# A change to a kernel

A Trainium2 kernel in raw Bass. Each change is traced through the code before it is run; then its result is given, and at the end why.

## The inputs

From the reference program:

~~~python
kernel_name = 'mk_seq_postln_d1_jaxref_r8_1c47c1'
_drawn_inputs = setup_inputs
def setup_inputs(seed: int=0):
    np.random.seed(seed)
    _w = jnp.asarray
    def _L0_attn_setup():
        import jax, jax.numpy as jnp
        import numpy as np
        NUM_HEADS = 16
        WINDOW_SIZE = 32
        key = jax.random.key(seed)
        ks = jax.random.split(key, 5)
        B, S, H = (2, 256, 128)
        scale = 0.02
        return {'x': jax.random.normal(ks[0], (B, S, H), dtype=jnp.float32), 'Wq': jax.random.normal(ks[1], (H, H), dtype=jnp.float32) * scale, 'bq': jnp.zeros((H,), dtype=jnp.float32), 'Wk': jax.random.normal(ks[2], (H, H), dtype=jnp.float32) * scale, 'bk': jnp.zeros((H,), dtype=jnp.float32), 'Wv': jax.random.normal(ks[3], (H, H), dtype=jnp.float32) * scale, 'bv': jnp.zeros((H,), dtype=jnp.float32), 'Wo': jax.random.normal(ks[4], (H, H), dtype=jnp.float32) * scale, 'bo': jnp.zeros((H,), dtype=jnp.float32)}
    _L0_attn_in = _L0_attn_setup()
    def _L0_ffn_setup():
        import jax, jax.numpy as jnp
        import numpy as np
        D = 128
        H = 512
        E = 8
        TOPK = 2
        CAP_F = 1.25
        key = jax.random.key(seed)
        ks = jax.random.split(key, 6)
        sc = 0.02
        return {'x': jax.random.normal(ks[0], (4, 256, D), jnp.float32), 'Wg': jax.random.normal(ks[1], (D, E), jnp.float32) * sc, 'bg': jnp.zeros((E,), jnp.float32), 'W1': jax.random.normal(ks[2], (E, D, H), jnp.float32) * sc, 'W2': jax.random.normal(ks[3], (E, D, H), jnp.float32) * sc, 'W3': jax.random.normal(ks[4], (E, H, D), jnp.float32) * sc}
    _L0_ffn_in = _L0_ffn_setup()
    _d = {'L0_attn_x': _L0_attn_in['x'], 'L0_attn_Wq': _L0_attn_in['Wq'], 'L0_attn_bq': _L0_attn_in['bq'], 'L0_attn_Wk': _L0_attn_in['Wk'], 'L0_attn_bk': _L0_attn_in['bk'], 'L0_attn_Wv': _L0_attn_in['Wv'], 'L0_attn_bv': _L0_attn_in['bv'], 'L0_attn_Wo': _L0_attn_in['Wo'], 'L0_attn_bo': _L0_attn_in['bo'], 'L0_ffn_Wg': _L0_ffn_in['Wg'], 'L0_ffn_bg': _L0_ffn_in['bg'], 'L0_ffn_W1': _L0_ffn_in['W1'], 'L0_ffn_W2': _L0_ffn_in['W2'], 'L0_ffn_W3': _L0_ffn_in['W3']}
    _x0 = _d['L0_attn_x']
    _d['L0_attn_x'] = jax.random.normal(jax.random.fold_in(jax.random.key(seed), 1), (4, 512, 128), dtype=_x0.dtype)
    del _x0
    return _d
def setup_inputs(seed=0):
    import zlib
    import numpy as np
    out = dict(_drawn_inputs(seed))
    spreads = {'L0_attn_bq': (0.0, 0.8),
     'L0_attn_bk': (0.0, 0.8),
     'L0_attn_bv': (0.0, 0.379),
     'L0_attn_bo': (0.0, 0.1),
     'L0_ffn_bg': (0.0, 0.8)}
    factors = {'L0_attn_Wq': 8.0,
     'L0_attn_Wk': 8.0,
     'L0_attn_Wv': 6.36,
     'L0_ffn_Wg': 8.0,
     'L0_ffn_W1': 8.0,
     'L0_ffn_W2': 8.0,
     'L0_ffn_W3': 8.0}
    for name, (base, spread) in spreads.items():
        noise = np.random.default_rng([zlib.crc32(name.encode()), seed]).standard_normal(out[name].shape)
        drawn = base * np.exp(spread * noise) if base else spread * noise
        out[name] = jnp.asarray(drawn.astype(out[name].dtype))
    for name, factor in factors.items():
        out[name] = (out[name] * factor).astype(out[name].dtype)
    return out
~~~

## The kernel

This version passes the check below. Parts that the changes do not touch are left out, as marked.

~~~python
from contextlib import ExitStack
import numpy as np
import concourse.bass as bass
from concourse import mybir
ALU = mybir.AluOpType
ACT = mybir.ActivationFunctionType
AX = mybir.AxisListType.X
F32 = mybir.dt.float32
F32R = mybir.dt.float32r
FP16 = mybir.dt.float16
BF16 = mybir.dt.bfloat16
I32 = mybir.dt.int32
P = 128
B, S, D = 4, 512, 128
T = B * S
NT = T // P
NH, HD = 16, 8
HG, NG = 4, 4
HALF = 16
QB, KW = 32, 64
UB = 8
UT = UB * QB
NU = T // UT
PAIRS = [(0, 2), (1, 3), (4, 6), (5, 7)]
SP = S + 2 * HALF
NTERM = 3
KR = NTERM * HG * HD
OC = 2 * HG * HD + 2
E, H, CAP = 8, 512, 320
HC = H // P
# ... lines 31 to 37 stand in the diff
SCALE = float(HD) ** -0.5
EPS = 1e-5
def constants():
# ... lines 41 to 50 left out
    half = np.zeros((P, 4 * P + QB + (S // QB) * KW), np.uint16)
# ... lines 52 to 58 left out
    for half in range(2):
        for i, pair in enumerate(PAIRS):
# ... lines 61 to 82 left out
def layer_kernel(nc, x, w_proj, b_rows, W1, W2, W3, c_half, c_aux, c_f32, c_disp, out):
    x_d = x.rearrange("b (t p) d -> b p t d", p=P)
    out_d = out.rearrange("b (t p) d -> b p t d", p=P)
    disp = nc.dram_tensor("dispatched", [E * CAP + 2 * T, ROW], F32).ap()
# ... lines 87 to 97 stand in the diff
            return ctx.enter_context(nc.semaphore(name))
        def sb(name, shape, dt, c=ctx):
            return c.enter_context(nc.sbuf_tensor(name, shape, dt))
        def ps(name, dt=F32):
            return ctx.enter_context(nc.psum_tensor(name, [P, 512], dt))
        w_hi = sb("w_hi", [P, E, 3 * H], F32R)
# ... lines 104 to 110 stand in the diff
        mv = sb("mv", [P, 4, 2], F32)
        vareps = sb("vareps", [P, 4], F32)
        rstd = sb("rstd", [P, 4], F32)
        mhalf = sb("mhalf", [P, 4], F32)
        shift = sb("shift", [P, 4], F32)
        actx = ExitStack()
        x_sb = sb("x_sb", [P, NT, D], F32, actx)
        xT_hi = sb("xT_hi", [P, 2, SP], FP16, actx)
        xT_lo = sb("xT_lo", [P, 2, SP], FP16, actx)
        wp_hi = sb("wp_hi", [P, 4, D], FP16, actx)
        wp_lo = sb("wp_lo", [P, 4, D], FP16, actx)
# ... lines 122 to 124 left out
        wg, bias = w_proj_sb[:, 4 * D:4 * D + E], w_proj_sb[:, 4 * D + E:4 * D + E + 3]
# ... lines 126 to 130 left out
        p32 = sb("p32", [P, 2, 512], F32, actx)
        p_hi = sb("p_hi", [P, 2, 512], FP16, actx)
        p_lo = sb("p_lo", [P, 2, 512], FP16, actx)
        o32 = sb("o32", [P, 2, NG * 64], F32, actx)
        o_hi = sb("o_hi", [P, 4, 2, P], FP16, actx)
        o_lo = sb("o_lo", [P, 4, 2, P], FP16, actx)
        rden = sb("rden", [P, NG, 2], F32, actx)
        rmask = sb("rmask", [P, NG, 2, HG], F32, actx)
        nmax = sb("nmax", [P, 2, UB * NG], F32, actx)
        nmax2 = sb("nmax2", [P, 2, UB * NG], BF16, actx)
        mT = sb("mT", [96, 2, P], BF16, actx)
        at_hi = sb("at_hi", [P, UT], FP16, actx)
        at_lo = sb("at_lo", [P, UT], FP16, actx)
        res = sb("res", [P, 2, D], F32, actx)
        x2T = sb("x2T", [P, S], F32, actx)
        half = sb("half", [P, 4 * P + QB + (S // QB) * KW], BF16, actx)
        identb, tri, onehot = half[:, 0:P], half[:, P:2 * P], half[0:QB, 2 * P:3 * P]
        merge = half[:, 3 * P:3 * P + QB].bitcast(FP16)
        mask = half[0:QB, 3 * P + QB:3 * P + QB + (S // QB) * KW].rearrange("j (b k) -> j b k", k=KW)
        aux = sb("aux", [96, 2, 4, NG, P], BF16, actx)
        ones = sb("ones", [P, P], BF16, actx)
# ... lines 152 to 157 left out
        label = sb("label", [P, TR, E], BF16, actx)
        seq = sb("seq", [P, TR, E], F32, actx)
        base = sb("base", [P, E], F32, actx)
        slot = sb("slot", [P, 2, TR], F32, actx)
        flat = sb("flat", [P, 2, TR], F32, actx)
        valid = sb("valid", [P, 2, TR], F32, actx)
# ... lines 164 to 170 stand in the diff
        xe = sb("xe", [P, 4, 3, ROW], F32, ectx)
        xeT_hi = sb("xeT_hi", [P, 2, CAP], F32R, ectx)
# ... lines 173 to 184 left out
        s_bank = [ps("s_bank0"), ps("s_bank1")]
        t_bank = [ps("t_bank0"), ps("t_bank1")]
        o_bank = [ps("o_bank0"), ps("o_bank1")]
        m_bank = [ps("m_bank0"), ps("m_bank1")]
        def mb(use):
            return m_bank[spare[use] % 2]
        def count(*use):
            return spare[use] + 1
        x_in = [sem(f"x_in{b}") for b in range(B)]
        wp_in, consts_in, aux_in, rows_in = map(sem, ("wp_in", "consts_in", "aux_in", "rows_in"))
        mT_rows, ret_rows = sem("mT_rows"), sem("ret_rows")
        zeroed, dram_set = sem("zeroed"), sem("dram_set")
        wp_split_hi, wp_split = sem("wp_split_hi"), sem("wp_split")
        spare_filled, spare_free = sem("spare_filled"), sem("spare_free")
# ... lines 199 to 202 left out
        qx_ve, qx_act, qx_gp = sem("qx_ve"), sem("qx_act"), sem("qx_gp")
        vx_hi_done = sem("vx_hi_done")
        s_filled, s_maxed = sem("s_filled"), sem("s_maxed")
        nmax_hi, nmax_split = sem("nmax_hi"), sem("nmax_split")
        t_filled, p32_done, p_hi_done, p_lo_done = map(sem, ("t_filled", "p32_done", "p_hi_done", "p_lo_done"))
        o_filled, o32_done, o_hi_done, o_lo_done = map(sem, ("o_filled", "o32_done", "o_hi_done", "o_lo_done"))
        at_hi_done = sem("at_hi_done")
        bo_added = sem("bo_added")
        var_done, rstd_done, x2_done, x2b_done = map(sem, ("var_done", "rstd_done", "x2_done", "x2b_done"))
        gap_done, egap_done, label_done = map(sem, ("gap_done", "egap_done", "label_done"))
        slot_done, index_done, rows_done, x2a_rows = map(sem, ("slot_done", "index_done", "rows_done", "x2a_rows"))
        sent = [sem(f"sent{i}") for i in range(len(GROUPS))]
        w_in = [sem(f"w_in{i}") for i in range(3)]
        w_hi_done, w_split = sem("w_hi_done"), sem("w_split")
# ... lines 217 to 226 left out
        def expand_wait(engine, u, half):
            engine.wait_ge(q3_in, 16 * NTERM * (u // 2 + 1))
            if u >= 2:
                engine.wait_ge(t_filled, 4 * (u - 2) + 2 * half + 2)
        def expand_aps(u, half, h):
            first = (u % 2) * UB + 4 * half
            src = q3[:, :, first * QB:(first + 4) * QB].rearrange("p g (b q) -> p g b q", q=QB)
            return src, qx[:, u % 2, :, 4 * half:4 * half + 4, h * QB:(h + 1) * QB]
# ... lines 235 to 238 left out
        def _(sp):
# ... lines 240 to 263 left out
            def w_load(n):
                e, part = divmod(n, 3)
                if n >= 3:
                    sp.wait_ge(w_split, n - 2)
                dst, src = w_raw[:, n % 3, :], (W1, W2, W3)[part][e]
                if part == 2:
                    dst, src = dst.rearrange("p (c d) -> p c d", c=HC), src.rearrange("(c p) d -> p c d", p=P)
                sp.dma_start(dst, src).then_inc(w_in[part], 16)
# ... lines 272 to 275 left out
            sp.dma_start(aux[:].rearrange("p a b c d -> p (a b c d)"), c_aux.bitcast(BF16)).then_inc(aux_in, 16)
            sp.dma_start(rows[:], b_rows.partition_broadcast(P)).then_inc(rows_in, 16)
            sp.dma_start(disp[0:E * CAP, :], c_disp).then_inc(dram_set, 16)
# ... lines 279 to 289 stand in the diff
                    parts_read(b, 0)
            for e in range(E):
                if e == 0:
                    for i, (_, n) in enumerate(GROUPS):
                        sp.wait_ge(sent[i], 16 * 2 * n)
# ... lines 295 to 308 left out
        def _(gp):
# ... lines 310 to 330 left out
            def w_split_third(n):
                e, part = divmod(n, 3)
                gp.wait_ge(w_in[part], 16 * (e + 1))
                cols = slice(part * H, (part + 1) * H)
                gp.wait_ge(w_hi_done, n + 1)
                gp.tensor_tensor(w_lo[:, e, cols], w_raw[:, n % 3, :], w_hi[:, e, cols].bitcast(F32),
                                 ALU.subtract).then_inc(w_split, 1)
            def o_low(n):
                j = n % 4
                gp.wait_ge(o_hi_done, n + 1)
                gp.tensor_tensor(o_lo[:, j].rearrange("p s (g c) -> p s g c", g=NG),
                                 o32[:, n % 2, :].rearrange("p (g s c) -> p s g c", g=NG, s=2),
                                 o_hi[:, j].rearrange("p s (g c) -> p s g c", g=NG),
                                 ALU.subtract).then_inc(o_lo_done, 1)
            steps = [1]
            def link(ins):
                steps[0] += 1
# ... lines 348 to 360 stand in the diff
                link(gp.tensor_scalar(f, pos[:, :, 0:n], -float(CAP), float(E * CAP), ALU.mult, ALU.add))
                link(gp.tensor_tensor(f, f, sl, ALU.add))
                link(gp.tensor_tensor(f, f, table(SM_FLAT), ALU.subtract))
# ... lines 364 to 371 stand in the diff
                gp.wait_ge(index_done, i + 1)
                gp.wait_ge(rows_done, i + 1)
# ... lines 374 to 384 stand in the diff
                gp.tensor_tensor(xb, xb, rows[:, 0:D].unsqueeze(1).to_broadcast([P, TR, D]), ALU.add).then_inc(bo_added, 1)
            expand(0, 0)
# ... lines 387 to 412 stand in the diff
                for j in range(3):
                    n = P if j < 2 else 64
                    gp.indirect_dma_start(
                        back, bass.IndirectOffsetOnAxis(ap=ret[0:n, e % 4, j:j + 1], axis=0),
                        ye[0:n, e % 2, j, :], None).then_inc(returned[e % 2], 16)
            for b in range(B + 1):
                if b < B:
                    gp.wait_ge(y_in[b], 32)
                    gp.tensor_tensor(y01[:, b, 0], y01[:, b, 0], y01[:, b, 1], ALU.add).then_inc(y_sum, 1)
# ... lines 422 to 429 left out
        def _(act):
            def o_high(n):
                act.wait_ge(o32_done, n + 1)
                if n % 4 == 0 and n >= 4:
                    act.wait_ge(spare_filled, count("AT", n // 4 - 1))
                act.activation(o_hi[:, n % 4].rearrange("p s (g c) -> p s g c", g=NG),
                               o32[:, n % 2, :].rearrange("p (g s c) -> p s g c", g=NG, s=2), ACT.Copy).then_inc(o_hi_done, 1)
            def prepare(what, i):
# ... lines 438 to 440 left out
                if what in "qk":
# ... lines 442 to 445 left out
                    act.activation(qk_hi[:, c, :], mb((what, i))[:, :], ACT.Identity,
                                   bias=bias[:, c:c + 1]).then_inc(qk_hi_done, 1)
                if what == "V":
                    act.wait_ge(spare_filled, count(what, i))
                    v = mb((what, i))[:, :].rearrange("p (a c) -> p a c", c=32)
                    act.activation(vx_hi[0:64, i % 2, :, 0:32], v[0:64], ACT.Copy).then_inc(vx_hi_done, 1)
                    act.activation(vx_hi[64:128, i % 2, :, 32:64], v[64:128], ACT.Copy).then_inc(vx_hi_done, 1)
            def expand(u, half):
                expand_wait(act, u, half)
                src, dst = expand_aps(u, half, 2)
                act.activation(dst, src, ACT.Copy, scale=small[0:KR, SM_ROW + 2:SM_ROW + 3]).then_inc(qx_act, 1)
            act.wait_ge(wp_in, 16)
            act.activation(wp_hi[:].rearrange("p a b -> p (a b)"), w_proj_sb[:, 0:4 * D], ACT.Copy).then_inc(wp_split_hi, 1)
            act.wait_ge(consts_in, 32)
            act.wait_ge(zeroed, 19)
            for what in ("xT", "q", "k"):
# ... lines 462 to 507 stand in the diff
            def expert_out(e):
                act.wait_ge(w3_done, HC * (e + 1))
                if e >= 2:
                    act.wait_ge(yb_filled, e - 1)
                act.activation(yT[:, e % 2, :], o_bank[e % 2][:, 0:CAP], ACT.Copy).then_inc(yT_done, 1)
# ... lines 513 to 537 left out
        def _(ve):
            steps = [0]
            def link(ins):
                steps[0] += 1
                ins.then_inc(chain, 1)
                ve.wait_ge(chain, steps[0])
# ... lines 544 to 564 left out
            def expand(u, half):
                expand_wait(ve, u, half)
                for h in range(2):
                    src, dst = expand_aps(u, half, h)
                    ve.tensor_scalar(dst, src, small[0:KR, SM_ROW + h:SM_ROW + h + 1], None, ALU.mult).then_inc(qx_ve, 1)
            def low_p(n):
                ve.wait_ge(p_hi_done, n + 1)
                if n >= 2:
                    ve.wait_ge(o_filled, n - 1)
                ve.tensor_tensor(p_lo[:, n % 2, :], p32[:, n % 2, :], p_hi[:, n % 2, :],
                                 ALU.subtract).then_inc(p_lo_done, 1)
            def normalise_first(n):
                ve.wait_ge(o_filled, n + 1)
                o = o_bank[n % 2][:, 0:NG * OC].rearrange("p (g c) -> p g c", g=NG)
                steps[0] += 1
                ve.reciprocal(rden[:], o[:, :, 64:66]).then_inc(chain, 1)
            def normalise(n):
                ve.wait_ge(chain, steps[0])
                o = o_bank[n % 2][:, 0:NG * OC].rearrange("p (g c) -> p g c", g=NG)
                link(ve.tensor_tensor(rmask[:], rden[:].unsqueeze(3).to_broadcast([P, NG, 2, HG]),
                                      small[:, SM_HEAD:SM_HEAD + HG].unsqueeze(1).unsqueeze(1).to_broadcast([P, NG, 2, HG]),
                                      ALU.mult))
                if n >= 2:
                    ve.wait_ge(o_lo_done, n - 1)
                ve.tensor_tensor(o32[:, n % 2, :].rearrange("p (g a c) -> p g a c", g=NG, a=8),
                                 o[:, :, 0:64].rearrange("p g (a c) -> p g a c", a=8),
                                 rmask[:].rearrange("p g s h -> p g (s h)").unsqueeze(3).to_broadcast([P, NG, 8, HD]),
                                 ALU.mult).then_inc(o32_done, 1)
            def route(i):
# ... lines 594 to 600 left out
                ve.tensor_tensor(g, mb(("LG", i))[:, 0:n * E].rearrange("p (t e) -> p t e", e=E),
                                 rows[:, D:D + E].unsqueeze(1).to_broadcast([P, n, E]), ALU.add).then_inc(spare_free, 1)
                ve.wait_ge(spare_free, count("LG", i))
                rev = small[:, SM_REV:SM_REV + E].unsqueeze(1).to_broadcast([P, n, E])
                for k in range(2):
# ... lines 606 to 610 left out
                    if k == 0:
                        link(ve.scalar_tensor_tensor(out=g, in0=pick[:, 0, 0:n], scalar=-3.0e38, in1=g,
                                                     op0=ALU.mult, op1=ALU.add))
                ve.tensor_tensor(label[:, 0:n], pick[:, 0, 0:n], pick[:, 1, 0:n], ALU.add).then_inc(label_done, 1)
# ... lines 615 to 621 stand in the diff
                link(ve.tensor_tensor(seq[:, 0:n], m[:, 0:n * E].rearrange("p (t e) -> p t e", e=E),
                                      base[:].unsqueeze(1).to_broadcast([P, n, E]), ALU.add))
                ve.tensor_tensor(base[:], m[:, TR * E:TR * E + E], base[:], ALU.add).then_inc(spare_free, 1)
# ... lines 625 to 631 left out
                ve.wait_ge(egap_done, i + 1)
                if i == 0:
                    ve.wait_ge(x2a_rows, 1)
                ve.wait_ge(x2b_done, i + 1)
                link(ve.tensor_scalar(wgt[:, 0, 0:n], egap[:, 0:n], 1.0, None, ALU.add))
                xa, xb = x2a[:, first:first + n, D], x2b[:, off:off + n, D]
                link(ve.reciprocal(xa, wgt[:, 0, 0:n]))
                ve.tensor_tensor(xb, xa, egap[:, 0:n], ALU.mult).then_inc(rows_done, 1)
            for what in ("xT", "q", "k"):
# ... lines 641 to 706 stand in the diff
                                 ALU.subtract).then_inc(xeT_split, 1)
                if e >= 4:
                    ve.wait_ge(returned[e % 2], 48 * ((e - 4) // 2 + 1))
                ve.wait_ge(xe_in[e % 4], 32 * (e // 4 + 1))
                ve.tensor_copy(ret[:, e % 4, 0:2], xe[:, e % 4, 0:2, D + 1]).then_inc(ret_done, 1)
                ve.tensor_copy(ret[0:64, e % 4, 2:3], xe[0:64, e % 4, 2, D + 1:D + 2]).then_inc(ret_done, 1)
# ... lines 713 to 750 left out
        def _(pe):
            def spare_bank(use):
                if spare[use] >= 2:
                    pe.wait_ge(spare_free, spare[use] - 1)
                return mb(use)
# ... lines 756 to 793 left out
            def output(n):
                u, j = divmod(n, 4)
                pe.wait_ge(p_lo_done, n + 1)
                if j == 0:
                    pe.wait_ge(spare_free, count("V", u))
                if n >= 2:
                    pe.wait_ge(o32_done, n - 1)
                for g in range(NG):
                    o = o_bank[n % 2][:, g * OC:(g + 1) * OC]
                    hi, lo = p_hi[:, n % 2, g * P:(g + 1) * P], p_lo[:, n % 2, g * P:(g + 1) * P]
                    pe.matmul(o, hi, vx_hi[:, u % 2, j * NG + g, :], start=True, stop=False)
                    pe.matmul(o, hi, vx_lo[:, u % 2, j * NG + g, :], start=False, stop=False)
                    mm = pe.matmul(o, lo, vx_hi[:, u % 2, j * NG + g, :], start=False, stop=True)
                mm.then_inc(o_filled, 1)
            def prepare(what, i):
# ... lines 809 to 813 left out
                if what in "qk":
# ... lines 815 to 821 left out
                    mm = pe.matmul(m[:, :], wp_lo[:, c, :], xh, start=False, stop=True)
                if what == "V":
                    for k, (first, _) in enumerate(PAIRS):
# ... lines 825 to 829 left out
                        mm = pe.matmul(o, xl, wp_hi[:, 2, :], start=False, stop=True)
                mm.then_inc(spare_filled, 1)
            pe.wait_ge(consts_in, 32)
# ... lines 833 to 895 stand in the diff
                    pe.wait_ge(spare_free, len(spare))
                if e >= 1:
                    pe.wait_ge(xeT_split, e)
                for j in range(3):
                    n = P if j < 2 else 64
                    mm = pe.transpose(m_bank[0][:, j * P:j * P + n], xe[0:n, e % 4, j, 0:D], f32c[0:n, 0:n])
                mm.then_inc(xeT_filled, 1)
            def up(m):
# ... lines 904 to 911 stand in the diff
                for bank, first in ((s_bank[m % 2], 0), (t_bank[m % 2], H)):
                    cols = slice(first + c * P, first + (c + 1) * P)
                    pe.matmul(bank[:, 0:CAP], w_hi[:, e, cols], xh, start=True, stop=False)
                    pe.matmul(bank[:, 0:CAP], w_hi[:, e, cols], xl, start=False, stop=False)
                    mm = pe.matmul(bank[:, 0:CAP], w_lo[:, e, cols], xh, start=False, stop=True)
                mm.then_inc(ab_filled, 1)
            def down(m):
# ... lines 919 to 922 left out
                cols = slice(2 * H + c * P, 2 * H + (c + 1) * P)
# ... lines 924 to 928 left out
            def expert_back(e):
# ... lines 930 to 932 left out
                for j in range(3):
                    n = P if j < 2 else 64
                    mm = pe.transpose(m_bank[1][0:n, j * D:(j + 1) * D], yT[:, e % 2, j * P:j * P + n], ident)
                mm.then_inc(yb_filled, 1)
            expert_in(0)
            for m in range(HC * E + LAG + 1):
# ... lines 939 to 941 left out
                    expert_in(m // HC + 1)
                if LAG <= m < HC * E + LAG:
# ... lines 944 to 972 stand in the diff
    from concourse.bass_utils import run_bass_kernel_spmd
    nc = bacc.Bacc("TRN2", target_bir_lowering=False, num_devices=1)
    biases = [np.asarray(v).reshape(D, 1) for v in (L0_attn_bq, L0_attn_bk, L0_attn_bv)]
# ... lines 976 to 991 left out
~~~

## The check

Each version is built for the chip and then run in the instruction-level simulator with its race detector on. The run must end, and the outputs must be finite and agree with the reference within bounds. A version can fail by a data race, a semaphore race, a deadlock, NaN or inf, wrong values, a read of memory that it has not written, or a refusal by the build. The simulator fills memory that was never written with NaN and refuses most reads of bytes that still belong to an earlier tile. The race detector takes semaphore waits and drains, with what follows from them, as order. Queue order serves between TensorE's matmuls and transposes, except in the row-tile case below; on another engine it does not order a compute instruction's write after an earlier compute instruction's read, whatever the distance. It also counts as data races, when nothing orders them, two engines on one PSUM bank and 32-partition quadrant, reads included; two matmuls from different row tiles of one tiling mode into one bank and quadrant; and two Pool instructions in which different Q7 cores both read or both write the same 16 partitions, the cores being counted from each operand's start partition. A wait on an engine's compute instruction covers its earlier compute instructions. Most reads of SBUF or PSUM bytes last written under another tensor's name are refused, padding included.

## Change 1, to the kernel above

~~~diff
--- before.py
+++ after.py
@@ -31,7 +31,10 @@
 ROW = D + 2
 TR = S // P
 GROUPS = [(0, 4), (4, 4), (8, 4), (12, 2), (14, 2)]
-ROUNDS = NU + 3
+SPU = 4
+LAG_K, LAG_O, LAG_H = 4, 5, 6
+STEPS = SPU * (NU + 3)
+RING = 8
 SM_HEAD, SM_ROW, SM_REV, SM_TOK, SM_DUMP, SM_FLAT, SM = 0, 4, 8, 16, 32, 64, 96
 LAG = 3
 BIG = -1.0e30
@@ -87,11 +90,8 @@
     back = nc.dram_tensor("returned", [2 * T + E * CAP, D], F32).ap()
     parts = nc.dram_tensor("qk_parts", [B, 2, 2, P, S], FP16).ap()
     order = [("xT", 0), ("q", 0), ("k", 0)]
-    for u in range(ROUNDS):
-        for j in range(4):
-            order += [use for use in after_step(u, j) if use[0] in PSUM_USES]
-        if u < NU:
-            order += [("mT", u)]
+    for s in range(STEPS):
+        order += [use for use in after_step(s) if use[0] in PSUM_USES]
     spare = {use: n for n, use in enumerate(order)}
     with ExitStack() as ctx:
         def sem(name):
@@ -104,7 +104,7 @@
         w_lo = sb("w_lo", [P, E, 3 * H], F32R)
         w_raw = sb("w_raw", [P, 3, H], F32)
         x2a = sb("x2a", [P, NT, ROW], F32)
-        x2b = sb("x2b", [P, TR, ROW], F32)
+        x2b = sb("x2b", [P, RING, ROW], F32)
         f32c = sb("f32c", [P, P + SM], F32)
         ident, small = f32c[:, 0:P], f32c[:, P:P + SM]
         stats = sb("stats", [P, 4, 6], F32)
@@ -164,7 +164,7 @@
         gap = sb("gap", [P, TR], F32, actx)
         egap = sb("egap", [P, TR], F32, actx)
         wgt = sb("wgt", [P, 2, TR], F32, actx)
-        index = sb("index", [P, 2, TR], I32, actx)
+        index = sb("index", [P, 2, RING], I32, actx)
         zero = sb("zero", [P, D], F32, actx)
         actx.close()
         ectx = ExitStack()
@@ -279,11 +279,10 @@
             sp.wait_ge(zeroed, 1)
             sp.dma_start(back[0:2 * T, :].rearrange("(p r) d -> p r d", p=P),
                          zero[:].unsqueeze(1).to_broadcast([P, 2 * T // P, D])).then_inc(dram_set, 16)
-            for u in range(NU):
-                for i in range(3):
-                    w_load(3 * u + i)
-                b = u // 2 + 1
-                if u % 2 == 0 and b < B:
+            for n in range(3 * E):
+                w_load(n)
+                if n % 4 == 2 and n // 4 + 1 < B:
+                    b = n // 4 + 1
                     parts_write(b, 0)
                     parts_write(b, 1)
                     parts_read(b, 1)
@@ -348,13 +347,12 @@
                 ins.then_inc(gp_chain, 1)
                 gp.wait_ge(gp_chain, steps[0])
             def expand(u, half):
-                if u < NU:
-                    expand_wait(gp, u, half)
-                    src, dst = expand_aps(u, half, 3)
-                    gp.tensor_scalar(dst, src, small[0:KR, SM_ROW + 3:SM_ROW + 4], 1.0, ALU.mult, ALU.mult).then_inc(qx_gp, 1)
-            def send(i):
+                expand_wait(gp, u, half)
+                src, dst = expand_aps(u, half, 3)
+                gp.tensor_scalar(dst, src, small[0:KR, SM_ROW + 3:SM_ROW + 4], 1.0, ALU.mult, ALU.mult).then_inc(qx_gp, 1)
+            def send_indices(i):
                 first, n = GROUPS[i]
-                off = first % TR
+                off = first % RING
                 f, v, sl, ix = flat[:, :, 0:n], valid[:, :, 0:n], slot[:, :, 0:n], index[:, :, off:off + n]
                 table = lambda at: small[:, at:at + 2 * NT].rearrange("p (k t) -> p k t", k=2)[:, :, first:first + n]
                 gp.wait_ge(slot_done, i + 1)
@@ -364,8 +362,8 @@
                 link(gp.tensor_scalar(v, sl, float(CAP), 1.0, ALU.is_le, ALU.mult))
                 link(gp.tensor_tensor(f, f, v, ALU.mult))
                 link(gp.tensor_tensor(f, f, table(SM_DUMP), ALU.add))
-                if i >= 1 and off == 0:
-                    gp.wait_ge(sent[i - 1], 16 * 2 * GROUPS[i - 1][1])
+                if first >= RING:
+                    gp.wait_ge(sent[first // TR - 2], 16 * 2 * TR)
                 link(gp.tensor_copy(ix, f))
                 gp.tensor_scalar(x2b[:, off:off + n, D + 1], small[:, SM_TOK + first:SM_TOK + first + n], float(T), 1.0,
                                  ALU.add, ALU.mult).then_inc(index_done, 1)
@@ -374,11 +372,12 @@
                 gp.wait_ge(x2b_done, i + 1)
                 if i == 0:
                     gp.wait_ge(dram_set, 32)
-                for t in range(n):
-                    for k in range(2):
-                        gp.indirect_dma_start(
-                            disp, bass.IndirectOffsetOnAxis(ap=index[:, k, off + t:off + t + 1], axis=0),
-                            x2a[:, first + t, :] if k == 0 else x2b[:, off + t, :], None).then_inc(sent[i], 16)
+            def send(i, t, k):
+                first = GROUPS[i][0]
+                off = first % RING + t
+                gp.indirect_dma_start(
+                    disp, bass.IndirectOffsetOnAxis(ap=index[:, k, off:off + 1], axis=0),
+                    x2a[:, first + t, :] if k == 0 else x2b[:, off, :], None).then_inc(sent[i], 16)
             def add_bias(b):
                 gp.wait_ge(spare_filled, count("xT", b))
                 xb = x_sb[:, b * TR:(b + 1) * TR, :]
@@ -387,26 +386,27 @@
             expand(0, 1)
             gp.wait_ge(rows_in, 16)
             add_bias(0)
-            for u in range(ROUNDS):
-                for j in range(4):
-                    if 1 <= u <= NU and j < 3:
-                        w_split_third(3 * (u - 1) + j)
-                    if 1 <= u <= NU and j >= 1:
-                        o_low(4 * (u - 1) + j - 1)
-                    if j == 2 and u + 1 < NU:
-                        expand(u + 1, 0)
-                    for what, i in after_step(u, j):
-                        if what == "WO":
-                            gp.wait_ge(var_done, i + 1)
-                            gp.tensor_tensor(rstd[:, 0:2], vareps[:, 0:2], mhalf[:, 0:2], ALU.pow).then_inc(rstd_done, 1)
-                        if what == "q":
-                            add_bias(i)
-                        if what == "RK":
-                            send(i)
-                if 1 <= u <= NU:
-                    o_low(4 * (u - 1) + 3)
-                if u + 1 < NU:
-                    expand(u + 1, 1)
+            to_send = []
+            for s in range(STEPS):
+                if 0 <= s - LAG_H < SPU * NU:
+                    o_low(s - LAG_H)
+                for what, i in after_step(s - 1):
+                    if what == "WO":
+                        gp.wait_ge(var_done, i + 1)
+                        gp.tensor_tensor(rstd[:, 0:2], vareps[:, 0:2], mhalf[:, 0:2], ALU.pow).then_inc(rstd_done, 1)
+                    if what == "q":
+                        add_bias(i)
+                    if what == "RK":
+                        send_indices(i)
+                        to_send += [(i, t, k) for t in range(GROUPS[i][1]) for k in range(2)]
+                if split_in(s) is not None:
+                    w_split_third(split_in(s))
+                if s < SPU * (NU - 1) and s % SPU >= 2:
+                    expand(s // SPU + 1, s % SPU - 2)
+                now = 1 if s < SPU * (NU + 1) else 2 if s < STEPS - 5 else len(to_send)
+                for tile in to_send[:now]:
+                    send(*tile)
+                to_send = to_send[now:]
             for e in range(E):
                 gp.wait_ge(ye_done, 3 * (e + 1))
                 gp.wait_ge(ret_done, 2 * (e + 1))
@@ -462,46 +462,42 @@
                 prepare(what, 0)
             expand(0, 0)
             expand(0, 1)
-            for u in range(ROUNDS):
-                for j in range(4):
-                    if 1 <= u <= NU:
-                        n = 4 * (u - 1) + j
-                        act.wait_ge(t_filled, n + 1)
-                        if n >= 2:
-                            act.wait_ge(p_lo_done, n - 1)
-                            act.wait_ge(o_filled, n - 1)
-                        act.activation(p32[:, n % 2, :], t_bank[n % 2][:, :], ACT.Exp, scale=SCALE).then_inc(p32_done, 1)
-                        act.activation(p_hi[:, n % 2, :], t_bank[n % 2][:, :], ACT.Exp, scale=SCALE).then_inc(p_hi_done, 1)
-                        if j >= 1:
-                            o_high(n - 1)
-                        if j < 3:
-                            w = 3 * (u - 1) + j
-                            act.wait_ge(w_in[w % 3], 16 * (w // 3 + 1))
-                            act.activation(w_hi[:, w // 3, (w % 3) * H:(w % 3 + 1) * H], w_raw[:, w % 3, :],
-                                           ACT.Copy).then_inc(w_hi_done, 1)
-                    if j == 2 and u + 1 < NU:
-                        expand(u + 1, 0)
-                    for what, i in after_step(u, j):
-                        if what in ("xT", "q", "k", "V"):
-                            prepare(what, i)
-                        if what == "AT":
-                            act.wait_ge(spare_filled, count(what, i))
-                            act.activation(at_hi[:], mb((what, i))[:, 0:UT], ACT.Identity, bias=bias[:, 2:3]).then_inc(at_hi_done, 1)
-                        if what == "copy":
-                            first, n = GROUPS[i]
-                            off = first % TR
-                            act.wait_ge(x2_done, first + n)
-                            if i >= 1 and off == 0:
-                                act.wait_ge(sent[i - 1], 16 * 2 * GROUPS[i - 1][1])
-                            act.activation(x2b[:, off:off + n, 0:D], x2a[:, first:first + n, 0:D], ACT.Copy).then_inc(x2b_done, 1)
-                        if what == "LG":
-                            act.wait_ge(gap_done, i + 1)
-                            n = GROUPS[i][1]
-                            act.activation(egap[:, 0:n], gap[:, 0:n], ACT.Exp).then_inc(egap_done, 1)
-                if 1 <= u <= NU:
-                    o_high(4 * (u - 1) + 3)
-                if u + 1 < NU:
-                    expand(u + 1, 1)
+            for s in range(STEPS):
+                if 0 <= s - LAG_H < SPU * NU:
+                    o_high(s - LAG_H)
+                for what, i in after_step(s - 1):
+                    if what in ("xT", "q", "k", "V"):
+                        prepare(what, i)
+                    if what == "AT":
+                        act.wait_ge(spare_filled, count(what, i))
+                        act.activation(at_hi[:], mb((what, i))[:, 0:UT], ACT.Identity, bias=bias[:, 2:3]).then_inc(at_hi_done, 1)
+                    if what == "XT2":
+                        first, n = GROUPS[i]
+                        off = first % RING
+                        act.wait_ge(x2_done, first + n)
+                        if first >= RING:
+                            act.wait_ge(sent[first // TR - 2], 16 * 2 * TR)
+                        act.activation(x2b[:, off:off + n, 0:D], x2a[:, first:first + n, 0:D], ACT.Copy).then_inc(x2b_done, 1)
+                n = s - LAG_K
+                if 0 <= n < SPU * NU:
+                    act.wait_ge(t_filled, n + 1)
+                    if n >= 2:
+                        act.wait_ge(p_lo_done, n - 1)
+                        act.wait_ge(o_filled, n - 1)
+                    act.activation(p32[:, n % 2, :], t_bank[n % 2][:, :], ACT.Exp, scale=SCALE).then_inc(p32_done, 1)
+                    act.activation(p_hi[:, n % 2, :], t_bank[n % 2][:, :], ACT.Exp, scale=SCALE).then_inc(p_hi_done, 1)
+                if split_in(s) is not None:
+                    w = split_in(s)
+                    act.wait_ge(w_in[w % 3], 16 * (w // 3 + 1))
+                    act.activation(w_hi[:, w // 3, (w % 3) * H:(w % 3 + 1) * H], w_raw[:, w % 3, :],
+                                   ACT.Copy).then_inc(w_hi_done, 1)
+                if s < SPU * (NU - 1) and s % SPU >= 2:
+                    expand(s // SPU + 1, s % SPU - 2)
+                for what, i in after_step(s - 1):
+                    if what == "LG":
+                        act.wait_ge(gap_done, i + 1)
+                        n = GROUPS[i][1]
+                        act.activation(egap[:, 0:n], gap[:, 0:n], ACT.Exp).then_inc(egap_done, 1)
             def expert_in(e):
                 act.wait_ge(xeT_filled, e + 1)
                 act.activation(xeT_hi[:, e % 2, :], m_bank[0][:, 0:CAP], ACT.Copy).then_inc(xeT_hi_done, 1)
@@ -615,7 +611,7 @@
                 ve.tensor_tensor(gap[:, 0:n], top[:, 1, 0:n], top[:, 0, 0:n], ALU.subtract).then_inc(gap_done, 1)
             def place(i):
                 first, n = GROUPS[i]
-                off = first % TR
+                off = first % RING
                 w = tmp[:, 0:n]
                 ve.wait_ge(spare_filled, count("RK", i))
                 m = mb(("RK", i))
@@ -641,66 +637,60 @@
                 prepare(what, 0)
             expand(0, 0)
             expand(0, 1)
-            for u in range(ROUNDS):
-                for j in range(4):
-                    if u < NU:
-                        n = 4 * u + j
-                        ve.wait_ge(s_filled, n + 1)
-                        ve.tensor_reduce(nmax[:, u % 2, 8 * j:8 * j + 8], s_bank[n % 2][:, :].rearrange("p (a k) -> p a k", k=KW),
-                                         AX, ALU.max, negate=True).then_inc(s_maxed, 1)
-                    if 1 <= u <= NU:
-                        if j >= 1:
-                            normalise_first(4 * (u - 1) + j - 1)
-                        low_p(4 * (u - 1) + j)
-                        if j >= 1:
-                            normalise(4 * (u - 1) + j - 1)
-                    if j == 2 and u + 1 < NU:
-                        expand(u + 1, 0)
-                    for what, i in after_step(u, j):
-                        if what in ("xT", "q", "k", "V"):
-                            prepare(what, i)
-                        if what == "AT":
-                            ve.wait_ge(at_hi_done, i + 1)
-                            ve.scalar_tensor_tensor(out=at_lo[:], in0=mb((what, i))[:, 0:UT], scalar=bias[:, 2:3],
-                                                    in1=at_hi[:], op0=ALU.add, op1=ALU.subtract).then_inc(spare_free, 1)
-                        if what == "WO":
-                            ve.wait_ge(spare_filled, count(what, i))
-                            ve.wait_ge(bo_added, i // 2 + 1)
-                            ve.tensor_tensor(res[:], mb((what, i))[:, 0:UT].rearrange("p (t d) -> p t d", t=2),
-                                             x_sb[:, 2 * i:2 * i + 2, :], ALU.add).then_inc(spare_free, 1)
-                            ve.wait_ge(spare_free, count(what, i))
-                            for t in range(2):
-                                link(ve.bn_stats(stats[:, t, :], res[:, t, :]))
-                            for t in range(2):
-                                link(ve.bn_aggr(mv[:, t, :], stats[:, t, :]))
-                            ve.tensor_scalar(vareps[:, 0:2], mv[:, 0:2, 1], EPS, None, ALU.add).then_inc(var_done, 1)
-                        if what == "XT2":
-                            ve.wait_ge(spare_filled, count(what, i))
-                            cols = GROUPS[i][1] * P
-                            ve.tensor_copy(x2T[:, 0:cols], mb((what, i))[:, 0:cols]).then_inc(spare_free, 1)
-                        if what == "LG":
-                            route(i)
-                        if what == "RK":
-                            place(i)
-                        if what == "norm":
-                            ve.wait_ge(rstd_done, i + 1)
-                            for t in range(2):
-                                ve.tensor_scalar(x2a[:, 2 * i + t, 0:D], res[:, t, :], mv[:, t, 0:1], rstd[:, t:t + 1],
-                                                 ALU.subtract, ALU.mult).then_inc(x2_done, 1)
-                            ve.wait_ge(x2_done, 2 * i + 2)
+            for s in range(STEPS):
+                u, j = divmod(s, SPU)
                 if u < NU:
-                    ve.wait_ge(s_maxed, 4 * u + 4)
-                    ve.tensor_copy(nmax2[:, 0, :], nmax[:, u % 2, :]).then_inc(nmax_hi, 1)
-                    ve.wait_ge(nmax_hi, u + 1)
-                    ve.tensor_tensor(nmax2[:, 1, :], nmax[:, u % 2, :], nmax2[:, 0, :], ALU.subtract).then_inc(nmax_split, 1)
-                if 1 <= u <= NU:
-                    normalise_first(4 * (u - 1) + 3)
-                    normalise(4 * (u - 1) + 3)
-                if u + 1 < NU:
-                    expand(u + 1, 1)
-                if u < NU:
-                    ve.wait_ge(spare_filled, count("mT", u))
-                    ve.tensor_copy(mT[0:64, u % 2, :], mb(("mT", u))[0:64, 0:64].bitcast(BF16)).then_inc(spare_free, 1)
+                    ve.wait_ge(s_filled, s + 1)
+                    ve.tensor_reduce(nmax[:, u % 2, 8 * j:8 * j + 8], s_bank[s % 2][:, :].rearrange("p (a k) -> p a k", k=KW),
+                                     AX, ALU.max, negate=True).then_inc(s_maxed, 1)
+                    if j == SPU - 1:
+                        ve.wait_ge(s_maxed, s + 1)
+                        ve.tensor_copy(nmax2[:, 0, :], nmax[:, u % 2, :]).then_inc(nmax_hi, 1)
+                        ve.wait_ge(nmax_hi, u + 1)
+                        ve.tensor_tensor(nmax2[:, 1, :], nmax[:, u % 2, :], nmax2[:, 0, :], ALU.subtract).then_inc(nmax_split, 1)
+                for what, i in after_step(s - 1):
+                    if what in ("xT", "q", "k", "V"):
+                        prepare(what, i)
+                    if what == "mT":
+                        ve.wait_ge(spare_filled, count(what, i))
+                        ve.tensor_copy(mT[0:64, i % 2, :], mb((what, i))[0:64, 0:64].bitcast(BF16)).then_inc(spare_free, 1)
+                    if what == "AT":
+                        ve.wait_ge(at_hi_done, i + 1)
+                        ve.scalar_tensor_tensor(out=at_lo[:], in0=mb((what, i))[:, 0:UT], scalar=bias[:, 2:3],
+                                                in1=at_hi[:], op0=ALU.add, op1=ALU.subtract).then_inc(spare_free, 1)
+                    if what == "WO":
+                        ve.wait_ge(spare_filled, count(what, i))
+                        ve.wait_ge(bo_added, i // 2 + 1)
+                        ve.tensor_tensor(res[:], mb((what, i))[:, 0:UT].rearrange("p (t d) -> p t d", t=2),
+                                         x_sb[:, 2 * i:2 * i + 2, :], ALU.add).then_inc(spare_free, 1)
+                        ve.wait_ge(spare_free, count(what, i))
+                        for t in range(2):
+                            link(ve.bn_stats(stats[:, t, :], res[:, t, :]))
+                        for t in range(2):
+                            link(ve.bn_aggr(mv[:, t, :], stats[:, t, :]))
+                        ve.tensor_scalar(vareps[:, 0:2], mv[:, 0:2, 1], EPS, None, ALU.add).then_inc(var_done, 1)
+                    if what == "norm":
+                        ve.wait_ge(rstd_done, i + 1)
+                        for t in range(2):
+                            ve.tensor_scalar(x2a[:, 2 * i + t, 0:D], res[:, t, :], mv[:, t, 0:1], rstd[:, t:t + 1],
+                                             ALU.subtract, ALU.mult).then_inc(x2_done, 1)
+                    if what == "XT2":
+                        ve.wait_ge(spare_filled, count(what, i))
+                        cols = GROUPS[i][1] * P
+                        ve.tensor_copy(x2T[:, 0:cols], mb((what, i))[:, 0:cols]).then_inc(spare_free, 1)
+                if 0 <= s - LAG_O < SPU * NU:
+                    normalise_first(s - LAG_O)
+                if 0 <= s - LAG_K < SPU * NU:
+                    low_p(s - LAG_K)
+                if 0 <= s - LAG_O < SPU * NU:
+                    normalise(s - LAG_O)
+                if s < SPU * (NU - 1) and j >= 2:
+                    expand(u + 1, j - 2)
+                for what, i in after_step(s - 1):
+                    if what == "LG":
+                        route(i)
+                    if what == "RK":
+                        place(i)
             def expert_in(e):
                 ve.wait_ge(xeT_hi_done, e + 1)
                 ve.tensor_tensor(xeT_lo[:, e % 2, :], m_bank[0][:, 0:CAP], xeT_hi[:, e % 2, :].bitcast(F32),
@@ -833,63 +823,59 @@
             pe.wait_ge(zeroed, 19)
             for what in ("xT", "q", "k"):
                 prepare(what, 0)
-            for u in range(ROUNDS):
-                for j in range(4):
-                    if u < NU:
-                        scores_q(4 * u + j)
-                    if 1 <= u <= NU:
-                        if u == 1 and j == 0:
-                            pe.wait_ge(aux_in, 16)
-                            pe.wait_ge(mT_rows, 2)
-                        scores_k(4 * (u - 1) + j)
-                        if j >= 1:
-                            output(4 * (u - 1) + j - 1)
-                    for what, i in after_step(u, j):
-                        if what not in PSUM_USES:
-                            continue
-                        if what in ("xT", "q", "k", "V"):
-                            prepare(what, i)
-                            continue
-                        m = spare_bank((what, i))
-                        first, n = GROUPS[i] if what in ("XT2", "LG", "RK") else (0, 0)
-                        if what == "AT":
-                            pe.wait_ge(o_lo_done, 4 * i + 4)
-                            for k, pair in enumerate(PAIRS):
-                                for s, blk in enumerate(pair):
-                                    o = m[:, blk * QB:(blk + 1) * QB]
-                                    pe.matmul(o, o_hi[:, k, s, :], merge, start=True, stop=False)
-                                    mm = pe.matmul(o, o_lo[:, k, s, :], merge, start=False, stop=True)
-                        if what == "WO":
-                            pe.wait_ge(spare_free, count("AT", i))
-                            for t in range(2):
-                                o, ah, al = m[:, t * D:(t + 1) * D], at_hi[:, t * P:(t + 1) * P], at_lo[:, t * P:(t + 1) * P]
-                                pe.matmul(o, ah, wp_hi[:, 3, :], start=True, stop=False)
-                                pe.matmul(o, ah, wp_lo[:, 3, :], start=False, stop=False)
-                                mm = pe.matmul(o, al, wp_hi[:, 3, :], start=False, stop=True)
-                        if what == "XT2":
-                            pe.wait_ge(x2_done, first + n)
-                            for t in range(n):
-                                mm = pe.transpose(m[:, t * P:(t + 1) * P], x2a[:, first + t, 0:D], ident)
-                        if what == "LG":
-                            pe.wait_ge(spare_free, count("XT2", i))
-                            for t in range(n):
-                                mm = pe.matmul(m[:, t * E:(t + 1) * E], x2T[:, t * P:(t + 1) * P], wg, start=True, stop=True)
-                        if what == "RK":
-                            pe.wait_ge(label_done, i + 1)
-                            for t in range(n):
-                                o = m[:, t * E:(t + 1) * E]
-                                for s in range(t + 1):
-                                    pe.matmul(o, tri if s == t else ones[:], label[:, s, :], start=(s == 0), stop=(s == t))
-                            for t in range(n):
-                                mm = pe.matmul(m[:, TR * E:(TR + 1) * E], ones[:], label[:, t, :], start=(t == 0), stop=(t == n - 1))
-                        mm.then_inc(spare_filled, 1)
-                if 1 <= u <= NU:
-                    output(4 * (u - 1) + 3)
-                if u < NU:
-                    m = spare_bank(("mT", u))
-                    pe.wait_ge(nmax_split, u + 1)
-                    pe.transpose(m[0:64, 0:64].bitcast(BF16), nmax2[:].rearrange("p s c -> p (s c)"),
-                                 identb).then_inc(spare_filled, 1)
+            for s in range(STEPS):
+                if s < SPU * NU:
+                    scores_q(s)
+                if 0 <= s - LAG_K < SPU * NU:
+                    if s == LAG_K:
+                        pe.wait_ge(aux_in, 16)
+                        pe.wait_ge(mT_rows, 2)
+                    scores_k(s - LAG_K)
+                if 0 <= s - LAG_O < SPU * NU:
+                    output(s - LAG_O)
+                for what, i in after_step(s):
+                    if what not in PSUM_USES:
+                        continue
+                    if what in ("xT", "q", "k", "V"):
+                        prepare(what, i)
+                        continue
+                    m = spare_bank((what, i))
+                    first, n = GROUPS[i] if what in ("XT2", "LG", "RK") else (0, 0)
+                    if what == "mT":
+                        pe.wait_ge(nmax_split, i + 1)
+                        mm = pe.transpose(m[0:64, 0:64].bitcast(BF16), nmax2[:].rearrange("p s c -> p (s c)"), identb)
+                    if what == "AT":
+                        pe.wait_ge(o_lo_done, 4 * i + 4)
+                        for k, pair in enumerate(PAIRS):
+                            for half_, blk in enumerate(pair):
+                                o = m[:, blk * QB:(blk + 1) * QB]
+                                pe.matmul(o, o_hi[:, k, half_, :], merge, start=True, stop=False)
+                                mm = pe.matmul(o, o_lo[:, k, half_, :], merge, start=False, stop=True)
+                    if what == "WO":
+                        pe.wait_ge(spare_free, count("AT", i))
+                        for t in range(2):
+                            o, ah, al = m[:, t * D:(t + 1) * D], at_hi[:, t * P:(t + 1) * P], at_lo[:, t * P:(t + 1) * P]
+                            pe.matmul(o, ah, wp_hi[:, 3, :], start=True, stop=False)
+                            pe.matmul(o, ah, wp_lo[:, 3, :], start=False, stop=False)
+                            mm = pe.matmul(o, al, wp_hi[:, 3, :], start=False, stop=True)
+                    if what == "XT2":
+                        pe.wait_ge(x2_done, first + n)
+                        for t in range(n):
+                            mm = pe.transpose(m[:, t * P:(t + 1) * P], x2a[:, first + t, 0:D], ident)
+                    if what == "LG":
+                        pe.wait_ge(spare_free, count("XT2", i))
+                        for t in range(n):
+                            mm = pe.matmul(m[:, t * E:(t + 1) * E], x2T[:, t * P:(t + 1) * P], wg, start=True, stop=True)
+                    if what == "RK":
+                        pe.wait_ge(label_done, i + 1)
+                        for t in range(n):
+                            o = m[:, t * E:(t + 1) * E]
+                            for before in range(t + 1):
+                                pe.matmul(o, tri if before == t else ones[:], label[:, before, :],
+                                          start=(before == 0), stop=(before == t))
+                        for t in range(n):
+                            mm = pe.matmul(m[:, TR * E:(TR + 1) * E], ones[:], label[:, t, :], start=(t == 0), stop=(t == n - 1))
+                    mm.then_inc(spare_filled, 1)
             def expert_in(e):
                 pe.wait_ge(xe_in[e % 4], 32 * (e // 4 + 1))
                 if e == 0:
@@ -904,8 +890,7 @@
                 e, c = divmod(m, HC)
                 if c == 0:
                     pe.wait_ge(xeT_split, e + 1)
-                if m == 0:
-                    pe.wait_ge(w_split, 3 * E)
+                    pe.wait_ge(w_split, 3 * (e + 1))
                 if m >= 2:
                     pe.wait_ge(h_done, m - 1)
                 xh, xl = xeT_hi[:, e % 2, :], xeT_lo[:, e % 2, :]
@@ -944,29 +929,32 @@
                     down(m - LAG)
                 if m % HC == (HC + LAG) % HC and m >= HC + LAG:
                     expert_back((m - HC - LAG) // HC)
-PSUM_USES = ("xT", "q", "k", "V", "AT", "WO", "XT2", "LG", "RK")
-def after_step(u, j):
+PSUM_USES = ("xT", "q", "k", "V", "mT", "AT", "WO", "XT2", "LG", "RK")
+def after_step(s):
+    u, j = divmod(s, SPU)
     uses = []
-    if 0 <= u - 2 < NU:
-        if j == 1:
-            uses.append(("AT", u - 2))
-        if j == 2:
-            uses.append(("WO", u - 2))
+    if s < 0:
+        return uses
+    if u < NU and j == SPU - 1:
+        uses.append(("mT", u))
+    if 0 <= u - 2 < NU and j >= 1:
+        uses.append(("", "AT", "WO", "norm")[j:j + 1] + (u - 2,))
     if u < NU and j == 0:
         uses.append(("V", u))
     if u < NU and u % 2 == 0 and u // 2 + 1 < B and j >= 1:
         uses.append(("", "xT", "q", "k")[j:j + 1] + (u // 2 + 1,))
     for i, (first, n) in enumerate(GROUPS):
-        if first + n == 2 * (u - 3) + 2:
-            if j == 2:
-                uses.append(("LG", i))
-            if j == 3:
+        after = 4 if first < RING else 3
+        if first + n == 2 * (u - after) + 2:
+            if j < 2:
+                uses.append((("XT2", "LG")[j], i))
+            if j == (SPU - 1 if u < NU else 2):
                 uses.append(("RK", i))
-    if 0 <= u - 3 < NU and j == 0:
-        uses.append(("norm", u - 3))
-        uses += [(what, i) for i, (first, n) in enumerate(GROUPS) if first + n == 2 * (u - 3) + 2
-                 for what in ("copy", "XT2")]
     return uses
+def split_in(s):
+    if s >= SPU * (NU + 1):
+        return 2 * NU + s - SPU * (NU + 1)
+    return (s - SPU) // 2 if s > SPU and s % 2 else None
 def kernel(L0_attn_x, L0_attn_Wq, L0_attn_bq, L0_attn_Wk, L0_attn_bk, L0_attn_Wv, L0_attn_bv, L0_attn_Wo, L0_attn_bo,
            L0_ffn_Wg, L0_ffn_bg, L0_ffn_W1, L0_ffn_W2, L0_ffn_W3):
     import concourse.bacc as bacc
~~~

### Trace

1. The diff, hunk by hunk.
   - Constants: `ROUNDS` goes; `SPU=4`, `LAG_K,LAG_O,LAG_H = 4,5,6`, `STEPS = 4*(8+3) = 44` and `RING = 8` come.
   - `order`/`spare`: the spare-bank order now follows `after_step(s)`, with `mT` inside it.
   - `x2b` and `index` grow from 4 to 8 slots.
   - SP: the weight loads run for n = 0..23, with the `parts` traffic after n = 2, 6, 10.
   - GpSimd: `send` is split into `send_indices(i)` and `send(i, t, k)`; a list `to_send` is drained a few DMAs per step; `o_low`, `w_split_third` and `expand` are re-placed.
   - ScalarE: flat step loop; the `x2b` copy moves to `XT2` and waits on `sent[first // TR - 2]`.
   - VectorE: flat step loop; the wait on `x2_done` after `norm` goes.
   - TensorE: flat step loop; `up` waits `w_split >= 3*(e+1)` per expert.
   - `after_step(s)` is rewritten, and `split_in(s)` is new.

2. Schedule numbers. `u, j = divmod(s, 4)`.
   - Group 0 (first+n=4, after=4): 2(u-4)+2=4 gives u=5; XT2 at s=20, LG 21, RK 23.
   - Group 1 (8, after=4): u=7; XT2 28, LG 29, RK 31.
   - Group 2 (12, after=3): u=8; XT2 32, LG 33, RK 34.
   - Group 3 (14): u=9; XT2 36, LG 37, RK 38.
   - Group 4 (16): u=10; XT2 40, LG 41, RK 42.
   The non-TensorE engines handle these at s+1 through `after_step(s - 1)`.

3. Does the ring of 8 protect slots? Group 2 reuses slots 0..3 and waits `sent[8//4-2] = sent[0] >= 128`. Groups 3 and 4 use slots 4,5 and 6,7 and wait `sent[1] >= 128`. Each old group has 4 tiles × 2 DMAs × 16 = 128. Slots and counts match, and VectorE's write of column D follows `ve.wait_ge(x2b_done, i + 1)`, which carries ScalarE's wait.

4. Removed wait after `norm`: can WO i+1 overwrite `res` while norm i reads it? On VectorE norm i is issued at step 4(i+2)+4, and AT i+1 at step 4(i+3)+2, so later. TensorE's WO i+1 waits `pe.wait_ge(spare_free, count("AT", i))`, raised by VectorE's later `at_lo` instruction, and VectorE then waits `spare_filled` for WO. The wait on that instruction covers the earlier norm reads. Ordered.

5. `nmax2`: written for u+1 at step 4u+7, after VectorE has waited at 4u+4 on `spare_filled` of `("mT", u)`, the transpose that reads it. No gap there.

6. SP: does `w_load` block `parts`? Before `parts_write(2)` stands `w_load(6)`, needing `w_split >= 4`, that is split 3 at s=11. `expand(4, 0)` wants the data at s=14. Before `parts_write(3)` stands `w_load(10)`, needing split 7 at s=19; `expand(6, 0)` is at s=22. The splits precede the consumers, so no cycle arises from this.

7. `split_in`: s=5→0, 7→1, …, 35→15; then s=36→16, 37→17, …, 43→23. All 24 thirds are covered. ScalarE performs split w at the same step in which GpSimd performs it, and GpSimd waits `gp.wait_ge(w_hi_done, n + 1)`.

8. GpSimd's DMA pace: `now = 1 if s < SPU * (NU + 1) else 2 if s < STEPS - 5 else len(to_send)`, i.e. 1 below s=36, 2 for 36..38, all from 39.
   - Group 0 is added at s=24; eight DMAs at s=24..31.
   - Group 1 is added at s=32; one each at s=32, 33, 34, 35 (4), two at s=36 (6), two at s=37 (8).
   - Group 2 is added at s=35 behind group 1's remainder.
   So `sent[0]` is fully issued at the end of GpSimd step 31, and `sent[1]` only at the end of step 37.

9. Can ScalarE's wait for group 2 be met? It handles XT2 2 at s=33 and waits `sent[0] >= 128`, issued in GpSimd step 31. That step's own needs are `o_low(25)` and `w_split_third(13)`, which wait on ScalarE step 31. It is met.

10. Can ScalarE's wait for group 3 be met? At s=37 ScalarE runs `after_step(36)`, with XT2 3: first=12 ≥ 8, so `act.wait_ge(sent[1], 128)`. ScalarE's order inside the step is `o_high(31)`, then this copy, then the split: `act.activation(w_hi[...]).then_inc(w_hi_done, 1)` for w=17. Before that split, ScalarE has raised `w_hi_done` to 17 (splits 0..16).

11. The last two DMAs of group 1 lie at the end of GpSimd step 37. Its order there is `o_low(31)` (ScalarE's `o_high(31)` comes before the copy, so this passes), nothing from `after_step(36)` since XT2 has no branch, then `w_split_third(17)`, then the `send` loop. `w_split_third(17)` waits `w_hi_done >= 18`.

12. The cycle: ScalarE waits for `sent[1] >= 128`; only six DMAs are issued, so it stands at 96; the seventh and eighth follow `w_split_third(17)` on GpSimd; that waits for `w_hi_done` 18; the eighteenth increment follows the waiting copy on ScalarE. Is there another source for either semaphore? The printed increments are only the split on ScalarE and `send(i, t, k)` on GpSimd. The waits stand in each engine's own instruction stream, and the Trainium skill's overview says the engines have separate streams that synchronize only through semaphores, so neither can pass its wait.

13. Does the cycle depend on timing? Both positions are fixed in unrolled program order. Faster DMAs change nothing, since the missing two are never issued. No other engine feeds the loop.

14. Remaining places, briefly. `up` waits three splits per expert, enough for that expert's columns. Group 4's copy at s=41 also waits on `sent[1]`, by then behind the same stall. `index` slots follow the same sent waits as `x2b`. `label` for group i+1 is written by `route` after `place(i)` waited on the matmuls that read it.

15. Forecast: no earlier unordered access was found in the printed lines, and the circular wait at step 37 between the ScalarE copy of group 3 and the GpSimd third 17 is met on every schedule. The version should hang there.

Verdict before the run: it deadlocks (chance of passing: 3 in 100).

### Result

The version deadlocked.

~~~text
DeadlockException: Deadlock detected!
simulate(): machine quiescent with 14 timeline(s) still parked — deadlock:
  Core 0: ACT waits for PL, PL waits for ACT.
  Core 0: ACT is stuck at I-1163 (Activation, kernel.py:480): sent1 (Sem152) is 96 and must be >= 128. PL I-534 (DMACopy, kernel.py:378) would add 16, but comes 2 instructions after I-531, where PL is stuck; 1 more instruction would add to it.
  Core 0: PL is stuck at I-531 (TensorTensor, kernel.py:335): w_hi_done (Sem159) is 17 and must be >= 18. ACT I-1165 (Activation,
~~~

## Trying a fix

Steps 10 to 12 found it: `sent1` at 96 is ACT's wait for the group 3 copy; `w_hi_done` at 17 is PL's in `w_split_third(17)`. The message is cut at I-1165. The sends need no split, so they should be issued before it.

~~~diff
--- before.py
+++ after.py
@@ -400,12 +400,12 @@
                         send_indices(i)
                         to_send += [(i, t, k) for t in range(GROUPS[i][1]) for k in range(2)]
+                now = 1 if s < SPU * (NU + 1) else 2 if s < STEPS - 5 else len(to_send)
+                for tile in to_send[:now]:
+                    send(*tile)
+                to_send = to_send[now:]
                 if split_in(s) is not None:
                     w_split_third(split_in(s))
                 if s < SPU * (NU - 1) and s % SPU >= 2:
                     expand(s // SPU + 1, s % SPU - 2)
-                now = 1 if s < SPU * (NU + 1) else 2 if s < STEPS - 5 else len(to_send)
-                for tile in to_send[:now]:
-                    send(*tile)
-                to_send = to_send[now:]
             for e in range(E):
                 gp.wait_ge(ye_done, 3 * (e + 1))
~~~

At step 37 GpSimd passes `o_low(31)`, which ScalarE feeds before its copy, then issues the last two group 1 DMAs. `sent[1]` reaches 128, the copy runs and split 17 follows. Each `send` still comes after its `send_indices`, and `up` still waits for `w_split`. Semaphore counts and space are unchanged. The remaining risk is a race or a circular wait in steps 38 to 43 or the expert phase, which the hang may have hidden. Chance of passing: 83 in 100.

The patched version passed the check.

The run confirms that the circular wait is gone and shows no further race, hang or wrong value; the patched version was not run on a chip. The patch cures the fault: the last two group 1 sends no longer stand behind split 17. It adds no wait and keeps the pacing, ring and schedule; within a GpSimd step, the split and `expand` now follow the sends. No second place needs mending.

## Why change 1 failed

The deciding rule comes from the code: both positions are fixed in unrolled program order. Before the change, `send(i)` issued all DMAs of a group at once, at its RK step, and ScalarE's copy that waits for them stood in a later round, so no split beside that copy could hold them back. A chip would be harmed too: its engines run their own streams and synchronize only through semaphores, and the Trainium skill's hang page lists unsatisfiable semaphore waits as a cause of kernel hangs (not run).

The trace in hindsight. The forecast of a hang was right, and steps 8 and 10 to 12 decided it.

Step 9 is false in "That step's own needs are `o_low(25)` and `w_split_third(13)`": `after_step(30)` also holds WO 5, so GpSimd waits `var_done` for 6 there, and `w_split_third(13)` waits `w_in[1]` as well. Neither needs ScalarE's step 33, so its conclusion stands.

Step 6 rests partly on the left-out `parts` lines; the patched version keeps that load order, the ring of 8 and the dropped `x2_done` wait, and its pass settles those doubts for the check. No second fault was named, and none showed.

To carry over. When DMAs are spread over the steps of an unrolled schedule, count for each wait on their semaphore the step in which the last one is issued, and check that nothing before it on the issuing engine needs, directly or through another engine, an increment that follows that wait.
